# A change to a kernel

A Trainium2 kernel in raw Bass. Each change is traced through the code before it is run; then its result is given, and at the end why.

## The inputs

From the reference program:

~~~python
kernel_name = 'mk_decoder_preln_d2_seqx_r4_38a69a'
~~~

The reference program's inputs, by name, type and shape:

~~~text
x: float32 [8, 256, 256]
ctx_768: float32 [8, 256, 192]
L0_attn_Wq: float32 [4, 256, 256]
L0_attn_bq: float32 [4, 256]
L0_attn_Wk: float32 [4, 256, 256]
L0_attn_bk: float32 [4, 256]
L0_attn_Wv: float32 [4, 256, 256]
L0_attn_bv: float32 [4, 256]
L0_attn_Wo: float32 [4, 256, 256]
L0_attn_bo: float32 [4, 256]
L0_attn_W1: float32 [4, 256, 1024]
L0_attn_b1: float32 [4, 1024]
L0_attn_W2: float32 [4, 1024, 256]
L0_attn_b2: float32 [4, 256]
L0_attn_g1: float32 [4, 256]
L0_attn_be1: float32 [4, 256]
L0_attn_g2: float32 [4, 256]
L0_attn_be2: float32 [4, 256]
L0_attn_gf: float32 [256]
L0_attn_bef: float32 [256]
L0_xattn_Wv: float32 [128, 256]
L0_xattn_bv: float32 [128]
L0_xattn_Wt: float32 [128, 192]
L0_xattn_bt: float32 [128]
L0_ffn_gate_w: float32 [256, 8]
L0_ffn_w0: float32 [256, 256]
L0_ffn_b0: float32 [256]
L0_ffn_w1: float32 [256, 256]
L0_ffn_b1: float32 [256]
L1_attn_in_proj_w: float32 [1024, 256]
L1_attn_in_proj_b: float32 [1024]
L1_attn_conv_w: float32 [512, 1, 4]
L1_attn_conv_b: float32 [512]
L1_attn_x_proj_w: float32 [96, 512]
L1_attn_dt_proj_w: float32 [512, 64]
L1_attn_dt_proj_b: float32 [512]
L1_attn_out_proj_w: float32 [256, 512]
L1_attn_out_proj_b: float32 [256]
L1_attn_A_log: float32 [512, 16]
L1_attn_D: float32 [512]
L1_xattn_Wq: float32 [256, 512]
L1_xattn_Wk: float32 [192, 512]
L1_xattn_Wv: float32 [192, 512]
L1_xattn_Wo: float32 [512, 256]
L1_xattn_bo: float32 [256]
L1_ffn_Wr: float32 [256, 8]
L1_ffn_br: float32 [8]
L1_ffn_W1: float32 [8, 256, 1024]
L1_ffn_b1: float32 [8, 1024]
L1_ffn_W2: float32 [8, 1024, 256]
L1_ffn_b2: float32 [8, 256]
~~~

## The kernel

This version passes the check below. Parts that the changes do not touch are left out, as marked.

~~~python
import numpy as np
import concourse.bass as bass
from concourse import mybir
from contextlib import ExitStack
F32 = mybir.dt.float32
BF16 = mybir.dt.bfloat16
I32 = mybir.dt.int32
I16 = mybir.dt.int16
ALU = mybir.AluOpType
ACT = mybir.ActivationFunctionType
AX = mybir.AxisListType.X
P = 128
B, S, D = 8, 256, 256
N = B * S
NT = N // P
KC = D // P
PAIRS = B // 2
TT = 4
W = TT * P
# ... lines 20 to 24 left out
HX, CT, E0 = 128, 192, 8
DI, NS, DTR, KCONV = 512, 16, 64, 4
BC = 2 * NS
IC = DI // P
NG = 2
UNITS = NS // NG * IC
QH, QD = 8, 64
QI = QH * QD
QC = QI // P
NE, EF, CAP = 8, 1024, N * 2 // 8
# ... lines 35 to 41 left out
END_STEPS = 5
HEAD_STEPS, TAIL_STEPS, CROSS_STEPS = 47, 5, 22
# ... lines 44 to 52 stand in the diff
C_MID = C_SLOT + 8
C_LOWER = C_MID + 1
C_ALL = C_LOWER + NE * NE
def shape_constants():
# ... lines 57 to 68 left out
    e = np.arange(NE)
    c[:, C_LOWER:C_ALL] = (e[None, :] < e[:, None]).reshape(1, -1)
    return c
class Steps:
    def __init__(self, eng, sem):
        self.eng, self.sem, self.base, self.n = eng, sem, 0, 0
# ... lines 75 to 78 left out
    def enter(self):
        self.start = self.base + self.n
    def at(self, done):
        self.base, self.n = self.start + done, 0
    def end_loop(self, times):
        assert self.n == self.per, (self.n, self.per)
        self.base, self.n = self.start + times * self.per, 0
    def mark(self, ins):
        self.n += 1
        ins.then_inc(self.sem, 1)
        return self.base + self.n
# ... lines 90 to 93 left out
    def apart(self, ins):
        self.n += 1
        ins.then_inc(self.sem, 1)
        hold(self.eng, self.sem, self.base + self.n)
def hold(eng, sem, value):
    eng.wait_ge(sem, value)
    eng.sem_inc(HELD[0], 1)
# ... lines 101 to 135 left out
def decoder(nc, t, out):
    ctx = ExitStack()
    def sem(name):
        return ctx.enter_context(nc.semaphore(name))
    ts = bass.ts
    ARENA = 51 * 1024 + 576
    arena = ctx.enter_context(nc.sbuf_tensor("arena", [P, ARENA], F32))
    keep = Arena(arena, 0)
    xst = keep(NT, D)
    hst = keep(NT, D)
    const = keep(C_ALL)
    stats, mv, ve, rstd = keep(TT, 6), keep(TT, 2), keep(TT), keep(TT)
    lgall = keep(NT, 8)
# ... lines 149 to 157 left out
    qkb, qkb1 = a(2 * KC), a(2 * KC)
    b1 = a(FM)
    hbuf, hT = a(TT, D), a(KC, W)
    expq = a(2 * KC, W)
# ... lines 162 to 172 left out
    EARLY = ARENA - (4 * HX + KC * E0 + KC * 2 * D + KC * 2 * DI + IC * (DTR + BC) + DI + IC * D + KC * NE
                     + 2 + 2 * IC + IC * KCONV + 3 * IC + 6 * D + NE + IC * NS)
# ... lines 175 to 179 left out
    w_r = a(KC, NE)
# ... lines 181 to 184 left out
    rows2 = a(4 * D + 2 * D + NE)
    r_gf, r_bef, r_out, r_xo = (rows2[:, i * D:(i + 1) * D] for i in range(4))
    r_pair, r_r = rows2[:, 4 * D:6 * D], rows2[:, 6 * D:6 * D + NE]
# ... lines 188 to 190 left out
    w_q, w_k, w_v, w_o = a(KC, QI), a(2, QI), a(2, QI), a(QC, D)
    uh_2, xn, xnT = a(NG, W), a(TT, D), a(KC, W)
    ctxT = a(2, W)
    STAGE = a.at
    dn = xn
    spare = hst[:, (PAIRS - 2) * TT:PAIRS * TT, :].rearrange("p t d -> p (t d)")
    tT, vT, tsq, vsq = (spare[:, i * W:(i + 1) * W] for i in range(4))
    tn = tsq
    eb = spare.rearrange("p (t d) -> p t d", t=TT)
    xr, xrT = hst[:, (PAIRS - 1) * TT:PAIRS * TT, :], xnT
    a = Arena(arena, STAGE)
    zs, xs, dt, dtx = a(IC, W), a(IC, W), a(IC, W), a(IC, W)
    dtr_bc, more = a(W), a(W)
    steps16 = [one.bitcast(I16).rearrange("p (n t) -> p n t", n=NG) for one in (dtr_bc, more)]
    dtr_bc = dtr_bc[0:DTR + BC, :]
    dtr, bc = dtr_bc[0:DTR, :], dtr_bc[DTR:DTR + BC, :]
    late = a.at
# ... lines 208 to 211 left out
    uh.append(uh_2)
    def chunks_at(at):
        return arena[:, at:at + IC * W].rearrange("p (c t) -> p c t", c=IC)
    xpad = arena[:, units_at:units_at + IC * 2 * (S + KCONV - 1)].rearrange("p (c s t) -> p c s t", c=IC, s=2)
    soft_e, soft_l, soft_d, soft_r = chunks_at(units_at), chunks_at(units_at + IC * W), dtx, chunks_at(late + 2 * NG * W)
    qT, kT, vv = a(QC, W), a(QC, W), a(TT, QI)
    mx, nm, sm = a(4, 2), a(4, 2), a(TT, QH)
    pexp, pT = [a(2, S) for _ in range(2)], [a(4, P) for _ in range(2)]
# ... lines 220 to 227 left out
    above, level = a(NT, NE, NE), a(NT, NE, NE)
    cnt, sel, top = a(NT, NE), a(NT, NE), [a(NT, NE) for _ in range(2)]
    picked, before, rank = a(NT, NE), a(NT, NE), a(NT, NE)
    lt, gate, rk, base, over, place = ([a(NT) for _ in range(2)] for _ in range(6))
# ... lines 232 to 241 left out
    rows_to = nc.dram_tensor("rows_to_experts", (NE * CAP, D), F32, kind="Internal").ap()
    bc_rows = nc.dram_tensor("bc_rows", (BC, W), F32, kind="Internal").ap()
    rows_back = nc.dram_tensor("rows_from_experts", (NE * CAP, D), F32, kind="Internal").ap()
    pa = [ctx.enter_context(nc.psum_tensor(f"pa{i}", [P, 512], F32)) for i in range(4)]
    pt = [ctx.enter_context(nc.psum_tensor(f"pt{i}", [P, 512], F32)) for i in range(2)]
    po = [ctx.enter_context(nc.psum_tensor(f"po{i}", [P, 512], F32)) for i in range(2)]
# ... lines 248 to 253 stand in the diff
    bvo_in, ln1_in, ln2_in = sem("bvo_in"), sem("ln1_in"), sem("ln2_in")
    dve_step, pool_step, act_step = sem("dve_step"), sem("pool_step"), sem("act_step")
# ... lines 256 to 260 left out
    qk_done, min_ready, exp_ready = sem("qk_done"), sem("min_ready"), sem("exp_ready")
# ... lines 262 to 270 left out
    w_cross_in = sem("w_cross_in")
    w_in_2, ctx_in, a_exp, a_ready = sem("w_in_2"), sem("ctx_in"), sem("a_exp"), sem("a_ready")
# ... lines 273 to 279 stand in the diff
    dtp_done, soft_ready, dt_ready, bc_kept = (sem(n) for n in ("dtp_done", "soft_ready", "dt_ready", "bc_kept"))
    rows_in, starts_ready = [sem(f"rows_in{j}") for j in range(2)], sem("starts_ready")
    da_ready, scan_done, hc_ready, ysum_done, yg_ready, proj_done = (
        sem(n) for n in ("da_ready", "scan_done", "hc_ready", "ysum_done", "yg_ready", "proj_done"))
    s2_done, nm_ready, pexp_ready = (sem(n) for n in ("s2_done", "nm_ready", "pexp_ready"))
    pT_done, pT_out, av2_done, at2_ready, wo2_done = (sem(n) for n in ("pT_done", "pT_out", "av2_done", "at2_ready", "wo2_done"))
    route_done, wo2_out = sem("route_done"), sem("wo2_out")
    u_ready, dtx_ready = sem("u_ready"), sem("dtx_ready")
    at2T_done, at2T_out = sem("at2T_done"), sem("at2T_out")
    xr_ready = sem("xr_ready")
    soft_e_ready, soft_u_ready, abs_ready, relu_ready = sem("soft_e_ready"), sem("soft_u_ready"), sem("abs_ready"), sem("relu_ready")
    logits_ready, sel_ready, rank_done, lt_ready, gexp_ready, places_ready = (
        sem(n) for n in ("logits_ready", "sel_ready", "rank_done", "lt_ready", "gexp_ready", "places_ready"))
# ... lines 293 to 307 left out
    def _(sp):
# ... lines 309 to 312 left out
        def layer_weights(l, first):
# ... lines 314 to 317 left out
            for tile, name in ((wq, "L0_attn_Wq"), (wk, "L0_attn_Wk"), (wv, "L0_attn_Wv")):
                sp.dma_start(tile, t[name][l].rearrange("(k p) n -> p k n", p=P)).then_inc(qkv_w_in, 16)
            after(kf_ready, KC)
            sp.dma_start(qkb, t["qk_bias"][l]).then_inc(qkv_w_in, 16)
# ... lines 322 to 340 left out
        for dst, name in ((w_sv, "sim_wv"), (w_gate, "gate"), (w_pair, "pair_w"), (w_in, "ssm_in"), (w_xp, "ssm_xp"),
                          (w_out, "ssm_out"), (w_r, "L1_ffn_Wr")):
            sp.dma_start(dst, t[name].rearrange("(k p) n -> p k n", p=P)).then_inc(w_in_2, 16)
        sp.dma_start(w_st[:, 0, :], t["sim_wt"][0:P, :]).then_inc(w_in_2, 16)
        sp.dma_start(w_st[DTR:P, 1, :], t["sim_wt"][P:CT, :]).then_inc(w_in_2, 16)
        for dst, name in ((w_dt, "ssm_dt"), (cols, "cols"), (acol, "a_log")):
            sp.dma_start(dst, t[name]).then_inc(w_in_2, 16)
# ... lines 348 to 351 left out
        for dst, name in ((w_q, "L1_xattn_Wq"), (w_o, "L1_xattn_Wo")):
            sp.dma_start(dst, t[name].rearrange("(k p) n -> p k n", p=P)).then_inc(w_cross_in, 16)
        for dst, name in ((w_k, "L1_xattn_Wk"), (w_v, "L1_xattn_Wv")):
            sp.dma_start(dst[:, 0, :], t[name][0:P, :]).then_inc(w_cross_in, 16)
            sp.dma_start(dst[0:CT - P, 1, :], t[name][P:CT, :]).then_inc(w_cross_in, 16)
        def context(p, first, more, done):
            sp.dma_start(first, t["ctxT"][0:P, ts(p, W)]).then_inc(done, 16)
            sp.dma_start(more, t["ctxT"][P:CT, ts(p, W)]).then_inc(done, 16)
        def spread_rows(p):
# ... lines 361 to 366 left out
            for g in range(NS // NG):
# ... lines 368 to 371 left out
                for first, tile in ((0, Bs[g % 2]), (NS, Cs[g % 2])):
# ... lines 373 to 379 stand in the diff
            if p < PAIRS - 1:
# ... lines 381 to 399 left out
        for e in range(2, NE):
# ... lines 401 to 403 left out
        for e in range(NE - 2, NE):
# ... lines 405 to 410 left out
    def _(pool):
        step = Steps(pool, pool_step)
        def deviations(n, c, k):
            hold(pool, var_ready, n)
# ... lines 415 to 417 left out
        hold(pool, const_in, 16)
# ... lines 419 to 421 left out
        nc.gpsimd.tensor_copy(hbuf, hst[:, 0:TT, :]).then_inc(hbuf_ready, 1)
# ... lines 423 to 427 left out
        def layer(n, attn, ffn, end, after):
            m = n - 1
            if attn:
                la, p = attn
            if after is not None:
                hold(pool, h_ready, 2 * n + 4)
                hold(pool, ht_done, 2 * n + 2)
                nc.gpsimd.tensor_copy(hbuf, hst[:, ts(after, TT), :]).then_inc(hbuf_ready, 1)
            if ffn:
                groups = 4 * m if end is None else 4 * m + end
                step.at(groups)
                lf = ffn[0]
                for s in range(2):
# ... lines 441 to 446 stand in the diff
            if attn:
# ... lines 448 to 454 stand in the diff
                    deviations(PAIRS + groups + 2 + s + 1, 2 * s, 2)
# ... lines 456 to 459 left out
        pool.sem_inc(xf_kept, 1)
        step.enter()
        def send_rows(first, end, places):
# ... lines 463 to 465 left out
            for i in range(first, end):
                for k in range(2):
                    nc.gpsimd.indirect_dma_start(
                        out=rows_to, out_offset=bass.IndirectOffsetOnAxis(ap=into[k][:, i:i + 1], axis=0), in_=hst[:, i, :], in_offset=None,
                        bounds_check=NE * CAP - 1, oob_is_err=False).then_inc(scattered, 16)
        def mixer(p, q, n):
# ... lines 472 to 483 left out
            if q is not None:
                deviations(GROUPS + groups + more + 1, 0, TT)
                hold(pool, xr_ready, q + 1)
                if p is None:
                    pool.sem_inc(xf_kept, 1)
                else:
                    nc.gpsimd.tensor_copy(hst[:, ts(q, TT), :], xr).then_inc(xf_kept, 1)
            if n is not None:
                hold(pool, dt_ready, 2 * n + 2)
# ... lines 493 to 496 left out
        for k in range(2):
            for j in range(2):
                pool.wait_ge(ye_kept[j], 16 * (NE // 2 - 1 + (1 - j if k == 0 else 1)))
            pool.wait_ge(order_ready, 2)
            rows = CAP * (NE - 1 + k)
# ... lines 502 to 507 left out
    def _(act):
        def layer(n, attn, ffn, end, after):
            m = n - 1
            def evacuate(k, dst, src):
                act.wait_ge(tr_done, 4 * n + k + 1)
                nc.scalar.copy(dst, src).then_inc(tr_out, 1)
            def input_evacuated(n, k):
                act.wait_ge(ht_done, 2 * n + k + 1)
                nc.scalar.copy(hT[:, k, :], po[k][:, :]).then_inc(ht_out, 1)
            def exponentials(first, end):
                for j in range(first, end):
                    act.wait_ge(min_ready, 4 * n + j + 1)
                    nc.scalar.activation(expq[:, j, :], expq[:, j, :], ACT.Exp).then_inc(exp_ready, 1)
            if not ffn:
# ... lines 522 to 525 left out
            if ffn:
                for s in range(2):
                    act.wait_ge(ytr_done, 2 * m + s + 1)
                    nc.scalar.copy(yT[:, :, s * S:(s + 1) * S], pt[s][:, :].rearrange("p (k t) -> p k t", k=KC)).then_inc(ytr_out, 1)
            if attn:
                exponentials(KC, 2 * KC)
            if ffn:
                act.wait_ge(w1_in, 32 * ffn[0] + 32)
            for half in range(2):
                if ffn:
                    for i in range(FM // 2 * half, FM // 2 * (half + 1)):
                        act.wait_ge(up_done, FM * m + i + 1)
                        nc.scalar.activation(gT[:, i, :], pa[(i + 2) % 4][:, :], ACT.Gelu, bias=b1[:, i:i + 1]).then_inc(gelu_ready, 1)
# ... lines 539 to 541 left out
            def weighed(tile):
                act.wait_ge(av_done, 4 * n + tile + 1)
                nc.scalar.copy(num[tile % 2], po[tile % 2][:, :].rearrange("p (b q) -> p b q", b=H // HB)).then_inc(num_out, 1)
# ... lines 545 to 562 left out
        step = Steps(act, act_step)
# ... lines 564 to 569 left out
        def mixer(p, q, n):
            heads, tails, ends = begun(p, q)
            def part(u):
                act.wait_ge(head_done, len(HEAD) * n + u + 1)
                return (bank_head if p is not None else late_banks[u % 4])[:, :]
# ... lines 575 to 580 left out
            def rows_out(u, s):
                nc.scalar.copy(xnT[:, :, s * S:(s + 1) * S], part(u).rearrange("p (k t) -> p k t", k=KC)).then_inc(head_a, 1)
# ... lines 583 to 616 left out
            def x_half(c):
                act.wait_ge(in_done, 8 * n + c + 1)
                a_(xpad[:, c, :, 3:3 + S], x_banks[c][:, :].rearrange("p (s t) -> p s t", s=2), ACT.Identity,
                   bias=in_b[:, c:c + 1]).then_inc(in_out, 1)
            def z_half(c):
                act.wait_ge(in_done, 8 * n + IC + c + 1)
                a_(zs[:, c, :], z_banks[c][:, :], ACT.Silu, bias=in_b[:, IC + c:IC + c + 1]).then_inc(in_out, 1)
# ... lines 624 to 632 stand in the diff
            def past_start(tile):
                return tile.rearrange("p n (s t) -> p (n s) t", s=2)[:, :, 1:]
            def decay_exp(i, p):
                g, c = i // IC, i % IC
                if i < IC:
                    act.wait_ge(dt_ready, 2 * p + 1 + i // 2)
                if i >= len(dA):
                    act.wait_ge(scan_done, UNITS * p + i - len(dA) + 1)
                for n in range(NG):
                    last = a_(past_start(dA[i % len(dA)])[:, 2 * n:2 * n + 2, :], dt[:, c, :].rearrange("p (s t) -> p s t", s=2)[:, :, 1:],
                              ACT.Exp, scale=acol[:, c, NG * g + n:NG * g + n + 1])
                return step.mark(last)
            def decay_steps(i, exped, p):
                step.passed(exped)
                if i == 0:
                    act.wait_ge(bc_kept, 16 * p + 16)
                if i >= 2:
                    act.wait_ge(da_ready, UNITS * p + i - 1)
                return step.mark(a_(past_start(steps16[i % 2]), past_start(dA[i % len(dA)]), ACT.Relu, scale=-DECAY_STEPS, bias=const[:, C_MID:C_MID + 1]))
            def decay_value(i, stepped):
                step.passed(stepped)
                a_(past_start(dA[i % len(dA)]), past_start(steps16[i % 2]), ACT.Copy, scale=-1.0 / DECAY_STEPS, bias=DECAY_TOP).then_inc(da_ready, 1)
            def cross(i):
                if i % 2 == 0 and 1 <= i // 2 <= 16:
# ... lines 657 to 660 left out
                        act.wait_ge(pT_done, 16 * q + u - 1)
                    for b in range(2):
# ... lines 663 to 668 stand in the diff
                    if u >= 2:
                        act.wait_ge(av2_done, 16 * q + u - 1)
                    nc.scalar.copy(pT[u % 2], bank_tr[:, :].rearrange("p (b i) -> p b i", b=4)).then_inc(pT_out, 1)
                if i % 8 == 3 and i >= 11:
                    act.wait_ge(at2T_done, 4 * q + (i - 11) // 8 + 1)
# ... lines 674 to 684 stand in the diff
                        cross(i)
                    if n is not None:
# ... lines 687 to 712 left out
            if n is not None:
# ... lines 714 to 720 left out
                nc.scalar.copy(dtr_bc, xp_bank[0:DTR + BC, :]).then_inc(xp_out, 1)
                z_half(1)
                for c in range(IC):
                    act.wait_ge(dtp_done, IC * n + c + 1)
                    a_(soft_e[:, c, :], dt_banks[c][:, :], ACT.Abs, bias=dt_b[:, c:c + 1]).then_inc(abs_ready, 1)
                act.wait_ge(abs_ready, IC * n + IC)
                halves = [slice(0, IC // 2), slice(IC // 2, IC)]
                for half in halves:
# ... lines 729 to 753 stand in the diff
            for j in range(2):
                for s in range(2):
                    act.wait_ge(tr3_done, 4 * q + 2 * j + s + 1)
                    nc.scalar.copy(xgT[:, :, s * S:(s + 1) * S], pt[s][:, :].rearrange("p (k t) -> p k t", k=KC)).then_inc(tr3_out, 1)
                act.wait_ge(we_in[j], 64 * q + 64)
                for m in range(EF // P):
                    act.wait_ge(up3_done, 16 * q + 8 * j + m + 1)
                    a_(gTe[:, m, :], pa[m % 4][:, :], ACT.Gelu, bias=b1e[j][:, m:m + 1]).then_inc(gelu3_ready, 1)
    @block.vector
    def _(dve):
        step = Steps(dve, dve_step)
        v = nc.vector
        def normalise(n, c, src, dst):
# ... lines 767 to 773 left out
            for i, one in enumerate(src):
                last = v.tensor_scalar(dst[i], one, mv[:, c + i, 0:1], rstd[:, c + i:c + i + 1], ALU.subtract, ALU.mult)
# ... lines 776 to 780 left out
        def first_rows(p):
            step.at(p)
            at = [bass.ds(p * TT + i, 1) for i in range(TT)]
            normalise(p + 1, 0, [xst[:, j, :].rearrange("p a d -> p (a d)") for j in at],
                      [hst[:, j, :].rearrange("p a d -> p (a d)") for j in at]).then_inc(h_ready, 2)
# ... lines 786 to 793 left out
        def layer(n, attn, ffn, end, after):
            m = n - 1
            ended = 0 if end is None else end
            step.at(n * ATTN_STEPS + m * FFN_STEPS + ended * END_STEPS if ffn else 0)
# ... lines 798 to 804 left out
            def scaled(group, s, rows, dst, gamma):
                dve.wait_ge(rstd_ready, PAIRS + 4 * m + ended + group + 1)
                for i in (2 * s, 2 * s + 1):
# ... lines 808 to 813 stand in the diff
                dve.wait_ge(h_ready, 2 * PAIRS + 2 * m)
                for s in range(2):
                    dve.wait_ge(wo_done, 2 * m + s + 1)
                    v.tensor_tensor(two(r1, s), pa[s][:, :].rearrange("p (t d) -> p t d", t=2), two(xb, s), ALU.add)\
                        .then_inc(r1_ready, 1)
                for s in range(2):
# ... lines 820 to 825 stand in the diff
            if attn:
# ... lines 827 to 836 stand in the diff
                        .then_inc(qf_ready if j < KC else kf_ready, 1)
# ... lines 838 to 841 left out
                for s in range(2):
                    dve.wait_ge(v_done, 2 * n + s + 1)
                    for i in range(2):
                        last = v.tensor_tensor(vaug[:, 2 * s + i, :, 0:HD],
                                               po[s][:, ts(i, D)].rearrange("p (h e) -> p h e", h=H),
                                               vecs[:, V_BV, :].rearrange("p (h e) -> p h e", h=H), ALU.add)
                    last.then_inc(vaug_ready, 1)
                for i in range(2 * KC):
                    dve.wait_ge(kv_done, 4 * n + i + 1)
                    v.tensor_tensor(kvm[:, i // KC, i % KC, :], pa[(i + 2) % 4][:, 0:KC * P], head_mask, ALU.mult)\
                        .then_inc(kvm_ready, 1)
            def mask_scores(tile):
                if tile >= 2:
                    dve.wait_ge(av_done, 4 * n + tile - 1)
                for g in range(4):
                    i = 4 * tile + g
                    dve.wait_ge(sc_done, 16 * n + i + 1)
                    v.tensor_tensor(scm[:, i % 8, :, :], pa[g][:, :].rearrange("p (h q) -> p h q", h=4),
                                    tri.unsqueeze(1).broadcast_to([P, 4, P]), ALU.mult).then_inc(scm_ready, 1)
            def divide(tile):
                dve.wait_ge(numT_done, 4 * n + tile + 1)
                num = pt[tile % 2][:, :].rearrange("p (h e) -> p h e", h=H)
# ... lines 864 to 867 left out
            def ffn_residual(s):
                dve.wait_ge(down_done, 2 * m + s + 1)
                dve.wait_ge(yb_ready, 2 * m + s + 1)
                v.tensor_tensor(two(r1, s), po[s][:, :].rearrange("p (t d) -> p t d", t=2), two(yb, s), ALU.add).then_inc(down_out, 1)
                dve.wait_ge(down_out, 2 * m + s + 1)
                statistics(s, r1)
            def ffn_normalised(s):
                scaled(2 + s, s, r1, r1, V_G2)
                v.tensor_tensor(hst[:, bass.ds(pf * TT + 2 * s, 2), :], two(r1, s), row(V_BE2, 2), ALU.add).then_inc(h_ready, 1)
            if attn:
                mask_scores(0)
            if ffn:
                ffn_residual(0)
            if attn:
                mask_scores(1)
            if ffn:
                ffn_residual(1)
            if attn:
                mask_scores(2)
                divide(0)
            if ffn:
                ffn_normalised(0)
            if attn:
                mask_scores(3)
                divide(1)
            if ffn:
                ffn_normalised(1)
            if attn:
                divide(2)
                divide(3)
            if end is not None:
                dve.wait_ge(w_in_2, W2_IN)
                hold(dve, h_ready, 2 * PAIRS + 2 * m + 2)
                rows_of = [hst[:, bass.ds(end * TT + i, 1), :].rearrange("p a d -> p (a d)") for i in range(TT)]
                pair = hst[:, ts(end, TT), :]
# ... lines 903 to 989 left out
        def mixer(p, q, n):
# ... lines 991 to 996 left out
            def wide(r, n):
                return r.unsqueeze(1).broadcast_to([P, n, r.shape[1]])
# ... lines 999 to 1049 left out
            def head(i):
                if i == 0:
                    statistics(rows_of(n))
                if i == 1:
                    if p is not None:
                        dve.wait_ge(tail_tr, p)
# ... lines 1056 to 1129 left out
            def convolved(c):
                dve.wait_ge(in_out, 8 * n + c + 1)
                dst = xs[:, c, :].rearrange("p (s t) -> p s t", s=2)
# ... lines 1133 to 1142 left out
            def step_sizes():
# ... lines 1144 to 1151 left out
                dve.wait_ge(relu_ready, IC * n + IC)
# ... lines 1153 to 1173 left out
            if p is not None:
                for c in range(IC):
                    dve.wait_ge(ysum_done, UNITS * p + UNITS - IC + c + 1)
                    step.after(v.scalar_tensor_tensor(dtx[:, c, :], xs[:, c, :], skip[:, c:c + 1], pa[c][:, :], ALU.mult, ALU.add))
# ... lines 1178 to 1184 left out
            if p is not None:
# ... lines 1186 to 1191 left out
                v.tensor_tensor(pair, pair, wide(r_out, TT), ALU.add).then_inc(xc_ready, 1)
                hold(dve, xc_ready, p + 1)
                statistics(rows)
            if q is not None:
                cross(UNITS + 3)
                dve.wait_ge(wo2_out, 4 * q + 4)
                step.apart(v.tensor_tensor(xst[:, ts(q, TT), :], xst[:, ts(q, TT), :], wide(r_xo, TT), ALU.add))
            if p is not None:
                if q is not None:
                    dve.wait_ge(tail_tr, p)
# ... lines 1202 to 1204 left out
            if n is not None:
                for c in range(IC):
                    dve.wait_ge(abs_ready, IC * n + c + 1)
                    v.tensor_scalar(dt[:, c, :], dt_banks[c][:, :], dt_b[:, c:c + 1], 0.0, ALU.add, ALU.max).then_inc(relu_ready, 1)
            if q is not None:
                scaled(cross_group + 1, rows_of(q), [xr[:, i, :] for i in range(TT)]).then_inc(xr_ready, 1)
            if n is not None:
# ... lines 1212 to 1218 stand in the diff
            assert step.n == want, (step.n, want)
        ssm_and_cross(dve, mixer)
# ... lines 1221 to 1227 left out
        def experts_out(q, first):
            for j in range(2):
# ... lines 1230 to 1232 left out
                for s in range(2):
                    dve.wait_ge(down3_done[j], 2 * q + s + 1)
                    v.tensor_tensor(two(ye[j], s), po[s][:, :].rearrange("p (t d) -> p t d", t=2),
                                    b2e[j].unsqueeze(1).broadcast_to([P, 2, D]), ALU.add).then_inc(ye_ready[j], 1)
        experts_out(0, True)
        with dve.Fori(1, NE // 2) as q:
# ... lines 1239 to 1249 left out
    def _(pe):
        mm = nc.tensor.matmul
        def transposed(dst, src):
            return nc.tensor.transpose(dst, src, ident)
        pe.wait_ge(const_in, 16)
        def layer(n, attn, ffn, end, after):
            m = n - 1
            def scores(tile):
                for e in range(4):
                    for g in range(4):
# ... lines 1260 to 1263 left out
                        last = mm(pa[g][:, ts(e, P)], keys, qf[ts(g, 32), c, ts(tile, P)], start=True, stop=True)
                        if e == 3:
                            last.then_inc(sc_done, 1)
            def weigh(tile):
                if tile >= 2:
                    pe.wait_ge(num_out, 4 * n + tile - 1)
                elif ffn:
                    pe.wait_ge(down_out, 2 * m + tile + 1)
                s, bank = tile // 2, po[tile % 2]
                for b in range(H // HB):
                    c, half = b // 2, b % 2
                    if tile % 2:
                        mm(bank[:, ts(b, P)], kvm[:, s, c, ts(half, P)], qf[:, c, ts(tile, P)], start=True, stop=True)
                    for j in range(HB):
# ... lines 1278 to 1281 left out
                        last = mm(bank[ts(j, VA), ts(b, P)], vaug[:, tile, h, :], scm[:, (4 * tile + g) % 8, e, :],
# ... lines 1283 to 1327 left out
            def values(s):
                for i in range(2):
                    for k in range(KC):
                        last = mm(po[s][:, ts(i, D)], hT[:, k, ts(2 * s + i, P)], wv[:, k, :], start=k == 0, stop=k == KC - 1)
                last.then_inc(v_done, 1)
# ... lines 1333 to 1338 left out
            if attn:
# ... lines 1340 to 1343 left out
                pe.wait_ge(qkv_w_in, 64 * la + 64)
                pe.wait_ge(ht_out, 2 * n + 2)
                for j in range(2 * KC):
# ... lines 1347 to 1352 left out
                    last.then_inc(qk_done, 1)
# ... lines 1354 to 1414 left out
        def ranks(first, end, ready):
# ... lines 1416 to 1418 left out
            mm(pa[1][:, at], ones, flat_sel[:, at], start=True, stop=True).then_inc(rank_done, 1)
        def mixer(p, q, n):
            heads, tails, ends = begun(p, q)
            late_base = LATE * tails + LATE_X * ends
# ... lines 1423 to 1430 left out
            def text():
# ... lines 1432 to 1434 left out
                mm(bank, w_st[DTR:P, 1, :], ctxN_more, start=False, stop=True).then_inc(head_done, 1)
            def text_norm():
                bank = part(1)
                pe.wait_ge(head_a, HEAD_A * n + 1)
                mm(bank, ones, tsq, start=True, stop=True).then_inc(head_done, 1)
# ... lines 1440 to 1452 left out
            def visual_norm():
                bank = part(5)
                pe.wait_ge(head_a, HEAD_A * n + 5)
                for i in range(TT):
                    last = mm(bank[:, i:i + 1], vsq[:, ts(i, P)], ones[:, 0:1], start=True, stop=True)
                last.then_inc(head_done, 1)
            def dots(s):
                bank = part(6 + s)
                pe.wait_ge(head_a, HEAD_A * n + 5)
                for i in range(2):
                    last = mm(bank[:, ts(i, S)], vT[:, ts(2 * s + i, P)], tT[:, s * S:(s + 1) * S], start=True, stop=True)
                last.then_inc(head_done, 1)
            def gates():
                bank = part(10)
                pe.wait_ge(head_a, HEAD_A * n + 8)
                for i in range(TT):
                    for c in range(KC):
                        last = mm(bank[:, ts(i, E0)], xnT[:, c, ts(i, P)], w_gate[:, c, :], start=c == 0, stop=c == KC - 1)
                last.then_inc(head_done, 1)
            def expert_pair(i):
                bank = part(11 + i)
                for c in range(KC):
                    last = mm(bank, xnT[:, c, ts(i, P)], w_pair[:, c, :], start=c == 0, stop=c == KC - 1)
                last.then_inc(head_done, 1)
            def in_half(m, bank):
                for c in range(KC):
                    last = mm(bank[:, :], w_in[:, c, ts(m, P)], xnT[:, c, :], start=c == 0, stop=c == KC - 1)
# ... lines 1480 to 1505 left out
            def state_sum(i):
                g, c = i // IC, i % IC
                pe.wait_ge(hc_ready, UNITS * p + i + 1)
                for n in range(NG):
                    last = mm(pa[c][:, :], ident, uh[i % len(uh)][:, n, :], start=g == 0 and n == 0, stop=g == NS // NG - 1 and n == NG - 1)
                last.then_inc(ysum_done, 1)
            def scores2(u):
# ... lines 1513 to 1517 left out
                for b in range(2):
                    last = mm(bank_score[:, b * S:(b + 1) * S], qT[ts(e, QD), 2 * j + b, ts(tile, P)],
                              kT[ts(e, QD), 2 * j + b, (tile // 2) * S:(tile // 2 + 1) * S], start=True, stop=True)
                last.then_inc(s2_done, 1)
            def weights_transposed(u):
                pe.wait_ge(pexp_ready, 16 * q + u + 1)
                if u:
# ... lines 1525 to 1530 stand in the diff
                last.then_inc(pT_done, 1)
# ... lines 1532 to 1537 stand in the diff
                    for k in range(2):
# ... lines 1539 to 1556 stand in the diff
                for c in range(KC):
                    for i in range(2):
                        last = transposed(bank[:, ts(2 * c + i, P)], xn[:, 2 * s + i, ts(c, P)])
# ... lines 1560 to 1566 stand in the diff
            def cross_scores(i):
# ... lines 1568 to 1577 stand in the diff
                    pe.wait_ge(pT_out, 16 * q + min(4 * tile + 5, 16))
                    for c in range(QC):
                        last = transposed(bank_tr[:, ts(c, P)], at2[:, ts(c, P)])
                    last.then_inc(at2T_done, 1)
                if i % 8 == 3 and i >= 11:
# ... lines 1583 to 1585 left out
                    for c in range(QC):
                        last = mm(bank_score[:, 0:D], at2T[:, c, :], w_o[:, c, :], start=c == 0, stop=c == QC - 1)
                    last.then_inc(wo2_done, 1)
            if p is not None:
                pe.wait_ge(soft_e_ready, 2 * p + 2)
                pe.wait_ge(relu_ready, IC * p + IC)
# ... lines 1592 to 1610 left out
            if p is not None:
# ... lines 1612 to 1614 left out
                for s in range(2):
                    for i in range(2):
                        for c in range(IC):
                            last = mm(proj_banks[s][:, ts(i, D)], dtx[:, c, ts(2 * s + i, P)], w_out[:, c, :], start=c == 0, stop=c == IC - 1)
# ... lines 1619 to 1621 left out
            if n is not None:
# ... lines 1623 to 1625 left out
                for c in range(IC):
                    pe.wait_ge(xs_ready, IC * n + c + 1)
                    last = mm(xp_bank[0:DTR + BC, :], w_xp[:, c, :], xs[:, c, :], start=c == 0, stop=c == IC - 1)
# ... lines 1629 to 1632 left out
                for c in range(IC):
# ... lines 1634 to 1639 left out
                    mm(dt_banks[c][:, :], w_dt[:, ts(c, P)], dtr, start=True, stop=True).then_inc(dtp_done, 1)
            if p is not None:
                pe.wait_ge(proj_added, 2 * p + 2)
            if q is not None:
                pe.wait_ge(wo2_out, 4 * q + 4)
# ... lines 1645 to 1650 stand in the diff
                for m in range(4):
                    if n is not None and m >= 2:
                        pe.wait_ge(in_out, 8 * n + 5 + m)
                    keys(m)
# ... lines 1655 to 1685 stand in the diff
            for j in range(2):
                pe.wait_ge(xg_in[j], 16 * q + 16)
                for s in range(2):
                    if j:
                        pe.wait_ge(tr3_out, 4 * q + s + 1)
                    for c in range(KC):
                        for i in range(2):
                            last = transposed(pt[s][:, ts(2 * c + i, P)], xg[j][:, 2 * s + i, ts(c, P)])
# ... lines 1694 to 1696 left out
                for m in range(EF // P):
                    if m >= 4:
                        pe.wait_ge(gelu3_ready, 16 * q + 8 * j + m - 3)
                    for c in range(KC):
                        last = mm(pa[m % 4][:, :], w1e[j][:, c, ts(m, P)], xgT[:, c, :], start=c == 0, stop=c == KC - 1)
# ... lines 1702 to 1704 left out
                for s in range(2):
                    for i in range(2):
                        for m in range(EF // P):
                            if s == 0 and i == 0:
                                pe.wait_ge(gelu3_ready, 16 * q + 8 * j + m + 1)
                            last = mm(po[s][:, ts(i, D)], gTe[:, m, ts(2 * s + i, P)], w2e[j][:, m, :], start=m == 0, stop=m == EF // P - 1)
                    last.then_inc(down3_done[j], 1)
        experts(0, True)
        with pe.Fori(1, NE // 2) as q:
            experts(q, False)
    ctx.close()
def host_arrays(inputs):
# ... lines 1717 to 1727 left out
    arrays["b1e_cols"] = f["L1_ffn_b1"].reshape(NE, EF // P, P).transpose(0, 2, 1)
# ... lines 1729 to 1733 left out
    arrays |= {
        "ctxT": f["ctx_768"].reshape(N, CT).T,
# ... lines 1736 to 1760 left out
~~~

## The check

Each version is built for the chip and then run in the instruction-level simulator with its race detector on. The run must end, and the outputs must be finite and agree with the reference within bounds. A version can fail by a data race, a semaphore race, a deadlock, NaN or inf, wrong values, a read of memory that it has not written, or a refusal by the build. The simulator fills memory that was never written with NaN and refuses most reads of bytes that still belong to an earlier tile. The race detector takes semaphore waits and drains, with what follows from them, as order. Queue order serves between TensorE's matmuls and transposes, except in the row-tile case below; on another engine it does not order a compute instruction's write after an earlier compute instruction's read, whatever the distance. It also counts as data races, when nothing orders them, two engines on one PSUM bank and 32-partition quadrant, reads included; two matmuls from different row tiles of one tiling mode into one bank and quadrant; and two Pool instructions in which different Q7 cores both read or both write the same 16 partitions, the cores being counted from each operand's start partition. A wait on an engine's compute instruction covers its earlier compute instructions. Most reads of SBUF or PSUM bytes last written under another tensor's name are refused, padding included.

## Change 1, to the kernel above

~~~diff
--- before.py
+++ after.py
@@ -44,9 +44,10 @@
 ACT_STEPS = 2 * UNITS
 CROSS_SLOTS = 36
 ROUTED_EARLY = 43
+VALUE_COPIES = (0, 1, 6, 8)
 HEAD = "AAAAAAVVAAVVVVVAA"
 HEAD_A, HEAD_V = HEAD.count("A"), HEAD.count("V")
-LATE, LATE_X = 14, 2
+LATE, LATE_X = 10, 2
 C_ID, C_TRI, C_STRICT, C_ONES, C_BD = 0, 128, 256, 384, 512
 C_EVEN = C_BD + KC * P
 C_ODD, C_MHALF, C_SLOT = C_EVEN + 1, C_EVEN + 2, C_EVEN + 6
@@ -248,6 +249,7 @@
     bank_head, bank_score, bank_tr, bank_av = pt[0], pt[1], po[0], po[1]
     x_banks, z_banks = (pt[0], pa[0], pa[1], pa[2]), (pa[0], pa[2], pt[0], pt[1])
     proj_banks, xp_bank = (pa[3], pt[0]), pa[1]
+    value_banks, route_banks, route_bank = (po[1], po[1], po[0], po[0]), (pa[2], pa[3]), pa[2]
     dt_banks, late_banks = (pa[3], pa[0], pa[1], pa[2]), (po[0], po[1], pt[0], pt[1])
     const_in, x_in = sem("const_in"), [sem(f"x_in{p}") for p in range(PAIRS)]
     qkv_w_in, wo_in, w1_in, w2_in = sem("qkv_w_in"), sem("wo_in"), sem("w1_in"), sem("w2_in")
@@ -273,7 +275,8 @@
     xn_ready, xc_ready, xf_kept = sem("xn_ready"), sem("xc_ready"), sem("xf_kept")
     ctxn_in, head_done, head_a, head_v = sem("ctxn_in"), sem("head_done"), sem("head_a"), sem("head_v")
     ge_ready, sil_ready = sem("ge_ready"), sem("sil_ready")
-    late_done, late_out, tail_tr, kv_used = sem("late_done"), sem("late_out"), sem("tail_tr"), sem("kv_used")
+    late_done, late_out, tail_tr = sem("late_done"), sem("late_out"), sem("tail_tr")
+    v2_done, v2_out = sem("v2_done"), sem("v2_out")
     proj_added = sem("proj_added")
     in_done, in_out, conv_ready, xs_ready, xp_done, xp_out = (
         sem(n) for n in ("in_done", "in_out", "conv_ready", "xs_ready", "xp_done", "xp_out"))
@@ -373,7 +376,7 @@
                     sp.dma_start(tile, bc_rows[first + g * NG:first + g * NG + NG, :].partition_broadcast(P)).then_inc(rows_in[g % 2], 16)
                 if g == 2:
                     if p:
-                        sp.wait_ge(kv_used, p)
+                        sp.wait_ge(v2_done, TT * p)
                     context(p, ctxT[:, 0, :], ctxT[0:CT - P, 1, :], ctx_in)
         context(0, ctxN, ctxN_more, ctxn_in)
         for p in range(PAIRS):
@@ -441,6 +444,8 @@
                     deviations(PAIRS + groups + s + 1, 2 * s, 2)
             if ffn:
                 hold(pool, ln2_in, 16 * lf + 16)
+                if attn:
+                    hold(pool, min_ready, 4 * n + 2)
                 for s in range(2):
                     hold(pool, y_ready, 2 * m + s + 1)
                     nc.gpsimd.tensor_tensor(two(yb, s), two(y, s), row(V_B2, 2), ALU.add).then_inc(yb_ready, 1)
@@ -448,7 +453,6 @@
                 hold(pool, bvo_in, 16 * la + 16)
                 if ffn:
                     hold(pool, r1_ready, 2 * m + 2)
-                    hold(pool, min_ready, 4 * n + 1)
                 nc.gpsimd.tensor_tensor(xb, hst[:, ts(p, TT), :], row(V_BO, TT), ALU.add).then_inc(xb_ready, 1)
             if ffn:
                 for s in range(2):
@@ -624,9 +628,9 @@
             def conv_silu(c):
                 act.wait_ge(conv_ready, IC * n + c + 1)
                 a_(xs[:, c, :], xs[:, c, :], ACT.Silu).then_inc(xs_ready, 1)
-            def late(k, dst, bank=None):
+            def late(k, dst, bank):
                 act.wait_ge(late_done, LATE * tails + LATE_X * ends + k + 1)
-                bank = (late_banks[k % 4] if bank is None else bank)[:, :]
+                bank = bank[:, :]
                 if len(dst.shape) == 3:
                     bank = bank.rearrange("p (k t) -> p k t", k=KC)
                 nc.scalar.copy(dst, bank).then_inc(late_out, 1)
@@ -663,6 +667,10 @@
                         last = a_(pexp[u % 2][:, b, :], bank_score[:, b * S:(b + 1) * S], ACT.Exp, bias=nm[:, u % 4, b:b + 1], scale=SCALE,
                                   accum_out=sm[:, tile, h0 + 2 * b:h0 + 2 * b + 1])
                     last.then_inc(pexp_ready, 1)
+                if i in VALUE_COPIES:
+                    m = VALUE_COPIES.index(i)
+                    act.wait_ge(v2_done, TT * q + m + 1)
+                    nc.scalar.copy(vv[:, m, :], value_banks[m][:, :]).then_inc(v2_out, 1)
                 if i % 2 == 1 and 0 <= (i - 3) // 2 < 16:
                     u = (i - 3) // 2
                     act.wait_ge(pT_done, 16 * q + u + 1)
@@ -674,11 +682,11 @@
                     nc.scalar.copy(at2T, bank_tr[:, :].rearrange("p (k t) -> p k t", k=QC)).then_inc(at2T_out, 1)
             if p is not None:
                 step.at(ACT_STEPS * p + 2)
-                stepped = step.base
                 for i in range(UNITS):
                     if i + 1 < UNITS:
                         exped = decay_exp(i + 1, p)
-                    decay_value(i, stepped)
+                    if i:
+                        decay_value(i, stepped)
                     if i + 1 < UNITS:
                         stepped = decay_steps(i + 1, exped, p)
                     if q is not None:
@@ -729,25 +737,25 @@
                     a_(soft_e[:, half], soft_e[:, half], ACT.Exp, scale=-1.0).then_inc(soft_e_ready, 1)
                 z_half(2)
                 z_half(3)
+            if q is not None:
+                for s in range(2):
+                    late(s, xrT[:, :, s * S:(s + 1) * S], route_banks[s])
+            if n is not None:
                 for k, half in enumerate(halves):
                     act.wait_ge(soft_u_ready, 2 * n + k + 1)
                     a_(soft_l[:, half], soft_d[:, half], ACT.Ln).then_inc(soft_ready, 1)
+            routed = LATE_X if q is not None else 0
             if p is not None:
                 for k in range(4):
-                    late(k, kT[:, k, :])
-                for s in range(2):
-                    late(4 + s, xnT[:, :, s * S:(s + 1) * S])
-                for k in range(4):
-                    late(6 + k, qT[:, k, :])
+                    late(routed + k, kT[:, k, :], late_banks[k])
+                for s in range(2):
+                    late(routed + 4 + s, xnT[:, :, s * S:(s + 1) * S], late_banks[s])
             if n is not None:
                 step.at(ACT_STEPS * n)
-                decay_steps(0, decay_exp(0, n), n)
+                decay_value(0, decay_steps(0, decay_exp(0, n), n))
             if p is not None:
                 for k in range(4):
-                    late(10 + k, vv[:, k, :])
-            if q is not None:
-                for s in range(2):
-                    late((LATE if p is not None else 0) + s, xrT[:, :, s * S:(s + 1) * S], pt[s])
+                    late(routed + 6 + k, qT[:, k, :], late_banks[(6 + k) % 4])
         ssm_and_cross(act, mixer)
         top_gates(NT - TT, NT, 2)
         with act.Fori(0, NE // 2) as q:
@@ -808,6 +816,9 @@
                     last = v.tensor_scalar(dst[:, i, :], rows[:, i, :], mv[:, i, 0:1], rstd[:, i:i + 1], ALU.subtract, ALU.mult)
                 step.after(last)
                 step.after(v.tensor_tensor(two(dst, s), two(dst, s), row(gamma, 2), ALU.mult))
+            def capped(j):
+                dve.wait_ge(qk_done, 4 * n + j + 1)
+                v.tensor_scalar(expq[:, j, :], pa[(j + 2) % 4][:, :], qkb[:, j:j + 1], 0.0, ALU.add, ALU.min).then_inc(min_ready, 1)
             if ffn:
                 lf, pf = ffn
                 dve.wait_ge(xb_ready, m + 1)
@@ -820,6 +831,9 @@
                     dve.wait_ge(r1_ready, 2 * m + s + 1)
                     statistics(s, r1)
                 dve.wait_ge(ln1_in, 16 * lf + 16)
+                if attn:
+                    dve.wait_ge(qkv_w_in, 64 * attn[0] + 64)
+                    capped(0)
                 for s in range(2):
                     scaled(s, s, r1, y, V_G1)
                     v.tensor_tensor(two(y, s), two(y, s), row(V_BE1, 2), ALU.add).then_inc(y_ready, 1)
@@ -827,10 +841,11 @@
                 la = attn[0]
                 dve.wait_ge(qkv_w_in, 64 * la + 64)
                 step.after(v.tensor_scalar(qkb1, qkb, 1.0, None, ALU.add))
+                if not ffn:
+                    capped(0)
                 for j in range(2 * KC):
-                    dve.wait_ge(qk_done, 4 * n + j + 1)
-                    v.tensor_scalar(expq[:, j, :], pa[(j + 2) % 4][:, :], qkb[:, j:j + 1], 0.0, ALU.add, ALU.min).then_inc(min_ready, 1)
-                for j in range(2 * KC):
+                    if j + 1 < 2 * KC:
+                        capped(j + 1)
                     dve.wait_ge(exp_ready, 4 * n + j + 1)
                     dst = (qf if j < KC else kf)[:, j % KC, :]
                     v.scalar_tensor_tensor(dst, pa[(j + 2) % 4][:, :], qkb1[:, j:j + 1], expq[:, j, :], ALU.add, ALU.max)\
@@ -1212,7 +1227,7 @@
                 step_sizes()
             if q is not None:
                 dve.wait_ge(route_done, q + 1)
-                v.tensor_tensor(lgall[:, ts(q, TT), :], po[0][:, 0:TT * NE].rearrange("p (t e) -> p t e", t=TT), wide(r_r, TT), ALU.add)\
+                v.tensor_tensor(lgall[:, ts(q, TT), :], route_bank[:, 0:TT * NE].rearrange("p (t e) -> p t e", t=TT), wide(r_r, TT), ALU.add)\
                     .then_inc(logits_ready, 1)
             want = (HEAD_STEPS if n is not None else 0) + (TAIL_STEPS if p is not None else 0) + (CROSS_STEPS if q is not None else 0)
             want += ROUTED_EARLY if p is None and n is None else 0
@@ -1525,6 +1540,8 @@
                     pe.wait_ge(pT_out, 16 * q + u)
                 if u >= 5 and u % 4 == 1:
                     pe.wait_ge(at2T_out, 4 * q + u // 4)
+                if u in (2, 3):
+                    pe.wait_ge(v2_out, TT * q + u + 1)
                 for b in range(2):
                     for k in range(2):
                         last = transposed(bank_tr[:, ts(2 * b + k, P)], pexp[u % 2][:, b, ts(k, P)])
@@ -1532,6 +1549,8 @@
             def weigh2(u):
                 tile, h0 = u // 4, 4 * (u % 4 // 2) + u % 2
                 pe.wait_ge(pT_out, 16 * q + u + 1)
+                if u == 0:
+                    pe.wait_ge(v2_out, TT * q + 2)
                 if u % 4 == 0 and tile:
                     pe.wait_ge(at2_ready, 4 * q + tile)
                 for b in range(2):
@@ -1539,18 +1558,21 @@
                         last = mm(bank_av[:, ts(h0 + 2 * b, QD)], pT[u % 2][:, 2 * b + k, :],
                                   vv[:, 2 * (tile // 2) + k, ts(h0 + 2 * b, QD)], start=k == 0, stop=k == 1)
                 last.then_inc(av2_done, 1)
+            routed = LATE_X if q is not None else 0
             def late_bank(k):
                 if k >= 4:
-                    pe.wait_ge(late_out, late_base + k - 3)
+                    pe.wait_ge(late_out, late_base + routed + k - 3)
                 return late_banks[k % 4][:, :]
             def keys(m):
                 bank = late_bank(m)
                 mm(bank, w_k[:, 0, ts(m, P)], ctxT[:, 0, :], start=True, stop=False)
                 mm(bank, w_k[0:CT - P, 1, ts(m, P)], ctxT[0:CT - P, 1, :], start=False, stop=True).then_inc(late_done, 1)
             def values(m):
-                bank = late_bank(10 + m)
+                bank = value_banks[m][:, :]
+                if m == 1:
+                    pe.wait_ge(v2_out, TT * q + 1)
                 mm(bank, ctxT[:, 0, ts(m, P)], w_v[:, 0, :], start=True, stop=False)
-                mm(bank, ctxT[0:CT - P, 1, ts(m, P)], w_v[0:CT - P, 1, :], start=False, stop=True).then_inc(late_done, 1)
+                mm(bank, ctxT[0:CT - P, 1, ts(m, P)], w_v[0:CT - P, 1, :], start=False, stop=True).then_inc(v2_done, 1)
             def tail_transposed(s):
                 bank = late_bank(4 + s)
                 pe.wait_ge(xn_ready, 3 * heads + tails + (3 if n is not None else 0) + 1)
@@ -1560,7 +1582,7 @@
                 last.then_inc(late_done, 1)
             def queries(m):
                 bank = late_bank(6 + m)
-                pe.wait_ge(late_out, late_base + 6)
+                pe.wait_ge(late_out, late_base + routed + 6)
                 for c in range(KC):
                     last = mm(bank, w_q[:, c, ts(m, P)], xnT[:, c, :], start=c == 0, stop=c == KC - 1)
                 last.then_inc(late_done, 1)
@@ -1568,10 +1590,14 @@
                 if i % 2 == 0 and i // 2 < 16:
                     scores2(i // 2)
             def cross(i):
+                if i < 2:
+                    values(i)
                 if i % 2 == 1 and i // 2 < 16:
                     weights_transposed(i // 2)
                 if i % 2 == 0 and 1 <= i // 2 <= 16:
                     weigh2(i // 2 - 1)
+                if i in (4, 6):
+                    values(i // 2)
                 if i % 8 == 2 and i >= 10:
                     tile = i // 8 - 1
                     pe.wait_ge(at2_ready, 4 * q + tile + 1)
@@ -1645,6 +1671,16 @@
             if n is not None:
                 in_half(IC + 2, z_banks[2])
                 in_half(IC + 3, z_banks[3])
+            if q is not None:
+                pe.wait_ge(xr_ready, q + 1)
+                if n is not None:
+                    pe.wait_ge(abs_ready, IC * n + IC)
+                    pe.wait_ge(relu_ready, IC * n + IC)
+                for s in range(2):
+                    for c in range(KC):
+                        for i in range(2):
+                            last = transposed(route_banks[s][:, ts(2 * c + i, P)], xr[:, 2 * s + i, ts(c, P)])
+                    last.then_inc(late_done, 1)
             if p is not None:
                 pe.wait_ge(w_cross_in, CROSS_W_IN)
                 pe.wait_ge(ctx_in, 32 * p + 32)
@@ -1655,31 +1691,21 @@
                 for s in range(2):
                     tail_transposed(s)
                 pe.sem_inc(tail_tr, 1)
+            if q is not None:
+                pe.wait_ge(late_out, late_base + routed)
+                for i in range(TT):
+                    for c in range(KC):
+                        last = mm(route_bank[:, ts(i, NE)], xrT[:, c, ts(i, P)], w_r[:, c, :], start=c == 0, stop=c == KC - 1)
+                last.then_inc(route_done, 1)
+            if p is not None:
                 for m in range(4):
                     queries(m)
-                for m in range(4):
-                    values(m)
-                pe.sem_inc(kv_used, 1)
-            if q is not None:
-                pe.wait_ge(xr_ready, q + 1)
-                if p is not None:
-                    pe.wait_ge(late_out, late_base + 12)
-                for s in range(2):
-                    for c in range(KC):
-                        for i in range(2):
-                            last = transposed(pt[s][:, ts(2 * c + i, P)], xr[:, 2 * s + i, ts(c, P)])
-                    last.then_inc(late_done, 1)
-                pe.wait_ge(late_out, late_base + (LATE if p is not None else 0) + 2)
-                for i in range(TT):
-                    for c in range(KC):
-                        last = mm(po[0][:, ts(i, NE)], xrT[:, c, ts(i, P)], w_r[:, c, :], start=c == 0, stop=c == KC - 1)
-                last.then_inc(route_done, 1)
-                if p is not None:
+                if q is not None:
                     pe.wait_ge(logits_ready, q + 1)
             if n is not None:
                 pe.wait_ge(in_out, 8 * n + 8)
             if p is not None:
-                pe.wait_ge(late_out, late_base + LATE)
+                pe.wait_ge(late_out, late_base + routed + LATE)
         ssm_and_cross(pe, mixer)
         ranks(NT - TT, NT, 2)
         def experts(q, first):
~~~

### Trace

1. Hunks in order.
 - Constants: `VALUE_COPIES = (0, 1, 6, 8)` is new, and `LATE` goes 14 to 10.
 - Banks: `value_banks` po1, po1, po0, po0; `route_banks` pa2, pa3; `route_bank` pa2.
 - Semaphores: `kv_used` goes; `v2_done` and `v2_out` come.
 - SP: the `ctxT` reload waits on `v2_done`.
 - Pool: the `min_ready` hold moves before yb and becomes 4n+2.
 - ACT: `late` takes an explicit bank, value copies enter `cross`, `decay_value(0)` moves to the previous mixer, and the late copies are reordered with route first.
 - DVE: `capped(0)` runs before the y scaling, capped is pipelined by one, and logits are read from pa2.
 - PE: values move into `cross`, route transposes go before keys, and route matmuls go between `tail_transposed` and queries.

2. Is DVE `capped` sound? It reads pa[(j+2)%4] after `qk_done` 4n+j+1 and writes `expq[:, j]`. `qkb` is covered by `qkv_w_in` 64*la+64, waited just before. Each j is called once: 0 early, then j+1 for j=0..2. `min_ready` still rises four per layer, in order. Pool's 4n+2 needs `capped(1)`, which stands before DVE's first `exp_ready` wait and does not need yb. The PE lines that place the qk products against the y transposes are partly left out, so nothing printed makes a cycle.

3. `ctxT` lifetime. Values for q read the context that keys read one mixer earlier under `ctx_in`. The reload for p waits `v2_done` 4p. With q = p-1, the four values bring it to 4(q+1) = 4p, and keys of p-1 are earlier on PE. That wait orders the DMA after every reader. Values(3) sits at slot 6 and needs ACT through slot 7, whose decay work reaches unit 8 (g=2), so it does not need the g=3 rows queued behind the SP wait.

4. Value banks, by slot (q=0).
 - i=0: values(0) to po1. ACT waits `v2_done` 1, copies, and `v2_out` becomes 1.
 - i=1: values(1) waits `v2_out` 1 and reuses po1.
 - i=2: `weigh2(0)` writes po1 after `v2_out` 2.
 - i=4: `weigh2(1)` waits `pT_out` 2, so po0 is empty, then values(2) writes it.
 - i=5: `weights_transposed(2)` waits `v2_out` 3, given by ACT at i=6. ACT's copy of pT for u=2 is at i=7, so no cycle.
 - i=6: `weigh2(2)` waits `pT_out` 3, then values(3) writes po0. ACT copies it at i=8, and u=3 waits `v2_out` 4.
 Tile 2 first reads vv[2] at u=8, well after. Every reuse is closed by a wait. The loop that interleaves PE units with `cross` is left out, so the zero slack at slots 0 and 1 cannot be fully settled.

5. Decay. The previous mixer has `decay_value(0, decay_steps(0, decay_exp(0, n), n))` near its end, and the loop has `if i:`. Unit 0 raises `da_ready` once, and unit 1 uses the `stepped` set at i=0. The name is defined before its first use. The count remains 32 per pair.

6. Late counts, p=1, q=0: routed = 2. PE raises `late_done` for route 2, keys 4, tail 2, queries 4. ACT copies k = 0,1; 2..5; 6,7; 8..11 in that order. The banks match: keys po0, po1, pt0, pt1; tail po0, po1; queries pt0, pt1, po0, po1. `late_bank(4)` waits base+2+1, the first key copied. The total of 12 is LATE + LATE_X. These counts agree.

7. PSUM for route. pa2 and pa3 are dt_banks[3] and [0], read by ACT Abs and DVE relu. PE waits `abs_ready` and `relu_ready` at IC*n+IC. `z_half(1)` reads pa2 on ACT before those Abs. Without n, `proj_added` 2p+2 covers pa3, and ysum in pa2 was read for dtx before the projection. The logits read pa2, and PE waits `logits_ready` before the next mixer.

8. Who writes and reads `xrT`? The kernel has `xr, xrT = hst[:, (PAIRS - 1) * TT:PAIRS * TT, :], xnT`, and the diff does not alter it, so `xrT` is the same bytes as `xnT`. The removed order was: tail copies to xnT, queries read it, then (after `late_out` base+12) the route transposes, the copy to xrT and the route matmuls. Now with p and q both set:
 - ACT: `late(s, xrT[...], route_banks[s])`, keys copies, `late(routed + 4 + s, xnT[...], late_banks[s])`.
 - PE: route transposes, keys, `tail_transposed(0)`, `tail_transposed(1)`, `wait_ge(late_out, late_base + routed)`, then route matmuls reading `xrT[:, c, ts(i, P)]`.

9. Does anything hold ACT's second write until the route matmuls have read? ACT's `late` waits only `late_done` base+routed+4+s+1, that is 7 and 8 beyond base. Those increments belong to `tail_transposed`, issued before the route matmuls, and a wait on them covers only earlier PE work. `route_done` is waited by DVE alone in the printed lines, before logits. In the other direction, PE's `late_out` wait of base+2 covers the route copies but not the tail copies. So the ACT write of `xnT` and PE's read as `xrT` are unordered. The first case is the mixer with p=1, q=0, n=2.

10. Could a left-out line separate them? The printed assignment binds `xrT` and the hunks use that name; no rebinding appears. If keys copies finish early, ACT overwrites the route input while or before PE multiplies with it, giving logits from the wrong activations as well. The tail copy of half 0 can even start while PE transposes half 1. The engines are independent and ordered only by semaphores, as the Trainium skill's architecture page states.

11. Weighing: a deadlock would need left-out interleavings and nothing printed shows one. The unordered read and write of `xnT` exists in every mixer with both p and q, on every schedule, and a detector would see it before outputs are compared. Wrong routing values would be the later symptom. The forecast is a data race in SBUF between ACT and PE.

Verdict before the run: it fails with a data race (chance of passing: 6 in 100).

### Result

The version failed with a data race.

~~~text
RaceCondition: Single-core race (core 0)
WRITE(arena) without proper synchronization with prior op READ(arena) which is PE instruction #4736, but this WRITE is only synchronized with PE instructions through #4731.
Prior Instruction I-11493 :  PE Matmult wait:S[late_out]>=R[PE_tmp_11490] out=[dt.float32@pa2_set:[[512, 128], [1, 8]]] in=[dt.float32@arena_set+51138:[[52800, 128], [1, 8]], dt.float32@arena_set+15351:[[52800, 128], [1, 128]]] start_tensor_calc=True stop_tensor_calc=False tile_size=(128, 128) tile_position=(0, 0) 
Current Instruction I-2986 : ACT TensorCopy wait:S[late_done]>=R[Activation_tmp_2983] out=[dt.float32@arena_set+15351:[[52800, 128], [512, 2], [1, 256]]] in=[dt.float32@po0_set:[[512, 128], [1, 512]]]  update:S[late_out]++1
~~~

## Trying a fix

Step 9 found this: ACT's I-2986 copies po0 into `xnT` at 15351, synchronized only through PE #4731, while PE #4736, a route matmul, reads `xrT` there. Route matmuls issued before `tail_transposed` bring that read under ACT's existing `late_done` wait, without another semaphore.

~~~diff
--- before.py
+++ after.py
@@ -1689,7 +1689,4 @@
                         pe.wait_ge(in_out, 8 * n + 5 + m)
                     keys(m)
-                for s in range(2):
-                    tail_transposed(s)
-                pe.sem_inc(tail_tr, 1)
             if q is not None:
                 pe.wait_ge(late_out, late_base + routed)
@@ -1699,4 +1696,7 @@
                 last.then_inc(route_done, 1)
             if p is not None:
+                for s in range(2):
+                    tail_transposed(s)
+                pe.sem_inc(tail_tr, 1)
                 for m in range(4):
                     queries(m)
~~~

Each tail copy waits for a tail transpose that now follows all route matmuls, so both halves of `xnT` are safe. The move leaves every count and the `late_done` order of route, keys, tail, queries unchanged. PE's wait for `late_base + routed` needs only the two route copies, which ACT makes before the keys, so no cycle appears. The remaining risk is a second fault hidden behind this one, in the value copies or left-out interleavings. Chance of passing: 82 in 100.

The patched version passed the check.

The run confirms the cure: both halves' tail copies now come after the route matmuls' reads, and no further fault showed in the simulator; the patched version was not run on a chip. The tail transposes now stand behind the route matmuls, as the queries already did, so the overlap of route matmuls with tail copies is given up. They already waited for the route copies through `late_bank(4)`. The rest of the change stays, and no hunk was tested alone.

## Why change 1 failed

The deciding rule is that engines are ordered only by semaphores, as the Trainium skill's architecture page states.

Before the change, the route transposes, copies and matmuls followed `queries`. The copy into `xrT` waited for transposes that PE issued after every read of `xnT`, and no tail copy stood between it and the route matmuls.

A chip would be exposed too: the tail rows can replace the route rows and give wrong logits (not run).

The trace in hindsight. The forecast was right, and by the real cause: steps 8 and 9 found the alias and the missing wait, and both hold. Steps 2 and 4 left doubts on omitted lines (the place of the qk products, the PE unit loop). The patched version keeps both arrangements, so the check found no fault there; that settles nothing about the chip. No second fault was named, and none showed.

To carry over. When a stage is moved ahead of another in a kernel that aliases buffers by name, resolve each alias to its bytes and check that the later stage's write is ordered after the earlier stage's last read. The wait for its own PSUM input is enough only where it also covers that read, as in the patched version, where PE issues the tail transposes after the route matmuls.
